# A change to a kernel

A Trainium2 kernel in raw Bass. Each change is traced through the code before it is run; then its result is given, and at the end why.

## The inputs

From the reference program:

~~~python
kernel_name = 'mk_cond_seq_d4_seqx_r4_e9a80c'
~~~

The reference program's inputs, by name, type and shape:

~~~text
x: float32 [4, 512, 288]
cond_1152: float32 [4, 288]
L0_cond_w_adaln: float32 [288, 1728]
L0_cond_b_adaln: float32 [1728]
L0_cond_w_qkv: float32 [288, 864]
L0_cond_b_qkv: float32 [864]
L0_cond_w_proj: float32 [288, 288]
L0_cond_b_proj: float32 [288]
L0_cond_w_gate: float32 [288, 4]
L0_cond_w1: float32 [4, 288, 1152]
L0_cond_b1: float32 [4, 1152]
L0_cond_w2: float32 [4, 1152, 288]
L0_cond_b2: float32 [4, 288]
L1_cond_W_qkv: float32 [288, 864]
L1_cond_b_qkv: float32 [864]
L1_cond_W_proj: float32 [288, 288]
L1_cond_b_proj: float32 [288]
L1_cond_W_fc1: float32 [288, 1152]
L1_cond_b_fc1: float32 [1152]
L1_cond_W_fc2: float32 [1152, 288]
L1_cond_b_fc2: float32 [288]
L1_cond_W_ada: float32 [288, 1728]
L1_cond_b_ada: float32 [1728]
L2_cond_P: float32 [288, 64]
L2_cond_W: float32 [2016, 288]
L2_cond_b: float32 [2016]
L3_cond_ln1_w: float32 [288]
L3_cond_ln1_b: float32 [288]
L3_cond_wq: float32 [288, 288]
L3_cond_wk: float32 [288, 288]
L3_cond_wv: float32 [288, 288]
L3_cond_wo: float32 [288, 288]
L3_cond_wo_b: float32 [288]
L3_cond_ln2_w: float32 [288]
L3_cond_ln2_b: float32 [288]
L3_cond_fc1_w: float32 [288, 1152]
L3_cond_fc1_b: float32 [1152]
L3_cond_fc2_w: float32 [1152, 288]
L3_cond_fc2_b: float32 [288]
L3_cond_ada_w: float32 [288, 1728]
L3_cond_ada_b: float32 [1728]
~~~

## The kernel

This version passes the check below. Parts that the changes do not touch are left out, as marked.

~~~python
from contextlib import ExitStack
import numpy as np
import concourse.bass as bass
from concourse import mybir
ALU = mybir.AluOpType
ACT = mybir.ActivationFunctionType
AX = mybir.AxisListType
F32 = mybir.dt.float32
F32R = mybir.dt.float32r
I32 = mybir.dt.int32
B, N, C = 4, 512, 288
NH = 16
HD = C // NH
HID = 4 * C
NE = 4
RD = 64
P = 128
TT = N // P
KC = 3
CW = C // KC
# ... lines 21 to 25 left out
AHEAD = 3
HG = 4
NG = NH // HG
# ... lines 29 to 31 left out
NU = TT * HG
SCALE = float(HD) ** -0.5
DOUBLINGS = 14
TAYLOR = 6
EPS = [1e-6, 1e-6, 1e-5]
NL = 3
MOD = 6 * C
COL_LN = QT
COL_FC = COL_LN + 4 * KC
# ... lines 41 to 56 stand in the diff
    prev, nxt = b > 0, b + 1 < B
    work = {(kt_, p): list(w) for kt_, p, w in (
        (0, "A", [("P", (4, None, 2, 3)[g])] if g != 1 else []), (1, "A", [("R", 1)]), (1, "B", [("on", -1)]), (2, "C", [("ot", 0)] if g == 0 else []),
        (3, "A", [("ot", 1)] if g == 0 else []), (3, "C", [("ot", 2)] if g == 0 else []))}
    own = {
        0: [(0, "B", [("LN1a", 0)]), (0, "C", [("V", 0)]), (1, "A", [("LN1b", 0)]), (1, "B", [("V", 1)]), (1, "C", [("LN1c", 0)]),
            (2, "A", [("V", 2), ("LN1d", 0)]), (2, "B", [("LN1e", 0)]), (2, "C", [("V", 3), ("LN1f", 0)]), (3, "A", [("LN1g", 0)]),
            (3, "B", [("LN1h", 0)])],
        1: [(0, "A", [("T1", 0)]), (0, "B", [("T1", 1)]), (0, "C", [("T1", 2)]), (1, "A", [("P", 0)]), (1, "B", [("P", 1), ("pj", 0)]),
            (1, "C", [("pj", 1)]), (2, "A", [("pj", 2), ("pj", 3)]), (2, "C", [("LN2a", 0)]), (3, "A", [("LN2b", 0)]), (3, "B", [("LN2c", 0)]),
            (3, "C", [("LN2d", 0)])],
        2: [(0, "A", [("LN2e", 0)]), (0, "B", [("LN2f", 0)]), (0, "C", [("LN2g", 0)]), (1, "A", [("LN2h", 0)]), (1, "C", [("T2", 0)]),
            (2, "A", [("T2", 1)]), (2, "C", [("T2", 2)]), (3, "B", [("lg", 0)])],
        3: [(1, "B", [("lt", 0)]), (2, "A", [("top2", 0)])],
# ... lines 71 to 74 left out
    for kind, arg in work.get((kt, place), []):
# ... lines 76 to 78 left out
            continue
        if kind in ("on", "ot") and g == 0 and not prev:
            continue
        if kind[:3] in ("T1", "LN1") and not nxt:
            continue
        if kind[:3] in ("pj", "T2", "LN2", "lg", "lt", "top") and not prev:
            continue
        if kind in ("lg", "lt", "top2") and l:
            continue
# ... lines 88 to 98 stand in the diff
    for g in range(NG):
        for kt in range(TT):
            tile(g, kt, (0, 1))
            others(g, kt, "A")
            tile(g, kt, (2, 3))
            others(g, kt, "B")
            pv(g, kt)
            others(g, kt, "C")
def banks_of_other_work():
# ... lines 108 to 113 left out
    for key in [("T2", c) for c in range(KC)] + [("lg", 0), ("lt", 0)]:
        table[("late", *key)] = SPARE
    for l in range(NL):
        for b in range(B):
            for g in range(NG):
                for kt in range(TT):
                    for place in "ABC":
                        for kind, arg in other_work(g, kt, place, l, b):
# ... lines 122 to 133 left out
def weights_at(j, first, last):
    return [k for k, at, when in ((0, 6, last), (1, 0, first), (2, 4, first)) if when and j == at]
# ... lines 136 to 140 left out
def kernel_body(nc, a, out):
    modd = nc.dram_tensor("mod_rows", [NL, B, MOD], F32).ap()
    qkd = nc.dram_tensor("qk_rows", [2 * NH, 2, HD, N], F32).ap()
    wpd = nc.dram_tensor("proj_rows", [NL, C, C], F32).ap()
    vd = nc.dram_tensor("skew_rows", [B, RD * RD], F32).ap()
    with ExitStack() as ctx:
        base = [nc.sbuf_base + 31 & ~31]
        def put(name, shape, dt, at):
            size = 4 * int(np.prod(shape[1:]))
            assert at + size <= nc.sbuf_usable_end, (name, at + size)
# ... lines 151 to 160 left out
        wfc, _ = put("wfc", [CW + 1, 2, KC, WF], F32, spare)
# ... lines 162 to 171 left out
        cols = keep("cols", [P, NL, NCOL])
        modcol = keep("modcol", [P, NL, 4, KC, B])
# ... lines 174 to 236 left out
        assert at <= shared
        gsb, _ = put("gsb", [B, 2, C], F32, region + 2 * 2 * NPAIR * N * 4)
        wf = (wfc[:, 0, :, :], wfc[:, 1, :, :])
# ... lines 240 to 242 left out
        names = """ld_const ld_x0 ld_x ld_cond ld_wf0 ld_wf1 ld_wf2 ld_wf3 ld_ada0 ld_ada1 ld_ada2 ld_skew ld_gate ld_wq ld_w ld_dense ld_wproj ld_p silu_done skew_zero
            skew_mm skew_out skew_stored0 skew_stored1 sk_tr sk_dve ex_mm ex_ev mod_mm gate_mm gate_cp mod_stored0 mod_stored1 mod_stored2 md_step
# ... lines 245 to 253 left out
        S = {n: ctx.enter_context(nc.semaphore(n)) for n in names}
        block = ctx.enter_context(nc.Block())
        def load_ada(eng, l):
            eng.dma_start(ada[0:CW, :, :], a["w_ada"][l][0:C].rearrange("(c p) n -> p c n", p=CW)).then_inc(S[f"ld_ada{l}"], 16)
            eng.dma_start(ada[CW:CW + 1, KC - 1, :], a["w_ada"][l][C:C + 1]).then_inc(S[f"ld_ada{l}"], 16)
        @block.sync
        def _(sp):
            sp.dma_start(silu[0:CW, :, :], a["condT"].rearrange("(c p) b -> p c b", p=CW)).then_inc(S["ld_cond"], 16)
            load_ada(sp, 0)
# ... lines 263 to 269 left out
            for dst, src in ((ident[:, :], a["ident"]), (cols[:, :, :], a["cols"]), (masks[:, :], a["masks"]), (onesr[:, :].bitcast(F32), a["ones"])):
                sp.dma_start(dst, src).then_inc(S["ld_const"], 16)
            load_attention_weights(0)
            for dst, src in ((lowmask[:, :, :, :], a["lowmask"]), (wgate[:, :, :], a["w_gate"].rearrange("c p e -> p c e"))):
                sp.dma_start(dst, src).then_inc(S["ld_const"], 16)
            for l in range(NL):
                def load_attention_gates():
                    sp.dma_start(gates[:, :, :], modd[l, :, 2 * C:3 * C].partition_broadcast(P)).then_inc(S["ld_gate"], 16)
# ... lines 278 to 286 left out
                def store_tile(i, tile):
# ... lines 288 to 291 left out
                    for part, done in enumerate(("hi_done", "lo_done")):
                        sp.wait_ge(S[done], i * QT + tile + 1)
                        sp.dma_start(qkd[o:o + QR[tile] // HD, part], qk[0:QR[tile], tile % 2, part, :].bitcast(F32)).then_inc(S[f"qk_st{tile % 2}"], 16)
                def stack(i, g):
                    if g == 0:
                        store_tile(i, 0)
                    store_tile(i, g + 1)
                    for tile in (g, g + 1):
                        sp.wait_ge(S[f"qk_st{tile % 2}"], stored(i, tile))
                    if i % B >= 2:
                        sp.wait_ge(S["st_mm"], NU * (NG * (i - 2) + g + 1))
                    o = 2 * HG * g
                    for to, row, src in ((qs, 0, qkd[o:o + HG]), (qs, 2 * HD, qkd[o:o + HG, 0:1]), (ks, 0, qkd[o + HG:o + 2 * HG, 0:1]),
                                         (ks, HD, qkd[o + HG:o + 2 * HG])):
                        for e in range(2):
                            part = src.rearrange("(p e) a d n -> e (a d) p n", e=2)[e]
                            at = HALF * e + row
                            sp.dma_start(to[at:at + part.shape[0], i % 2, 2 * g:2 * g + 2, :].bitcast(F32), part).then_inc(S[f"stack_ld{g}"], 16)
                def maxima(G, g):
                    sp.wait_ge(S["nmT_ready"], G + 1)
                    for row in range(2):
                        for e in range(2):
                            at = HALF * e + KMAX + row
                            sp.dma_start(qs[at:at + 1, G // NG % 2, 2 * g:2 * g + 2, :].bitcast(F32),
                                         nmT[HG * row + 2 * e:HG * row + 2 * e + 2, :].bitcast(F32)).then_inc(S[f"nm_ld{g % 2}"], 16)
# ... lines 317 to 326 stand in the diff
                    load_attention_gates()
                for b in range(B - 1):
# ... lines 329 to 335 stand in the diff
                            load_attention_gates()
                            sp.wait_ge(S["skew_zero"], 1)
                            for k in range(4):
                                o = slice(16 * k, 16 * k + 16)
                                sp.dma_start(skew[o, :, 16 * k:RD], vd.rearrange("b (i j) -> i b j", i=RD)[o, :, 16 * k:RD]).then_inc(S["ld_skew"], 16)
                        if g == 1:
                            maxima(b * NG + (G0 + g + 1), g + 1)
                        stack(b + (B * l + (g > 0)), (g + 3) % NG)
                        if g != 1:
                            maxima(b * NG + (G0 + g + 1), (g + 1) % NG)
                for g in range(NG - 1):
                    if g == 0:
                        stack(B * l + B - 1, NG - 1)
# ... lines 349 to 361 left out
                sp.dma_start(gates[:, :, :], modd[l, :, 5 * C:6 * C].partition_broadcast(P)).then_inc(S["ld_gate"], 16)
                load_bias(p)
                if l + 1 < NL:
# ... lines 365 to 372 left out
                            sp.wait_ge(S["evac_done"], TT * B * (p - 1) + TT)
                            load_bias(p)
            with sp.Fori(0, B) as b:
                sp.wait_ge(S["xm_done"], b * TT + (TT * B * (NE + 1) + TT))
                sp.dma_start(out.rearrange("b (t p) c -> p (b t) c", p=P)[:, bass.ds(b * TT, TT), :],
                             xres[:, bass.ds(b * TT, TT), :]).then_inc(S["out_done"], 16)
            sp.wait_ge(S["out_done"], 16 * B)
        @block.gpsimd
        def _(pool):
# ... lines 382 to 387 stand in the diff
            g.memset(neg, -1.0).then_inc(S["hh_init"], 1)
            g.memset(U[:, :, :], 0.0).then_inc(S["hh_init"], 1)
            g.memset(hmask[:, :], 1.0).then_inc(S["hh_init"], 1)
            g.memset(hones[:, :], 1.0).then_inc(S["hh_init"], 1)
            g.memset(hr[:, :], 0.0).then_inc(S["hh_init"], 1)
            pool.wait_ge(S["hh_init"], 6)
# ... lines 394 to 399 stand in the diff
                n[0] += 1
                ins.then_inc(S["hh_step"], 1)
                pool.wait_ge(S["hh_step"], n[0])
            def outer(row, w):
                step(g.tensor_tensor(hp[:, :, 0:w], row.unsqueeze(1).to_broadcast([CW, KC, w]),
                                     hvc[:, :].unsqueeze(2).to_broadcast([CW, KC, w]), ALU.mult))
                return hp[:, :, 0:w]
            def dots(M, v, j):
                w = RD - j
                prod = hp[:, :, 0:w]
                step(g.tensor_tensor(prod, M[:, :, j:RD], v.unsqueeze(2).to_broadcast([CW, KC, w]), ALU.mult))
# ... lines 411 to 442 left out
        def _(pe):
# ... lines 444 to 467 left out
            def modulation_gate(l, u, to):
# ... lines 469 to 472 left out
                ins.then_inc(S["gate_mm"], 1)
            def skew_rows(n, to):
                k, r, rows, j = SKEW[n]
                pe.wait_ge(S[f"ld_wf{k}"], 32)
                for c in range(KC):
                    kk = CW + (c == KC - 1)
                    ins = mm(ps[0:B, to, 0:rows * (RD - j)], silu[0:kk, c, :],
                             wf[k % 2][0:kk, c, r * RD:(r + rows) * RD].rearrange("p (i j) -> p i j", j=RD)[:, :, j:RD], start=(c == 0), stop=(c == KC - 1))
                ins.then_inc(S["skew_mm"], 1)
# ... lines 482 to 501 left out
            def attention_work(l, b, prev, nxt, reads):
                G, it = b * NG + B * NG * l, b + B * l
                when = [(l, b)]
                def bank_free(kind, key, sem, value):
                    n = BANK[when[0], kind, key]
                    if n in reads:
                        pe.wait_ge(S[reads[n][0]], reads[n][1])
                    reads[n] = (sem, value)
# ... lines 510 to 525 left out
                def turn_maxima(g):
                    n = bank_free("R", g % NG, "nmT_ready", G + (g + 1))
                    pe.wait_ge(S["nm_ready"], G + (g + 1))
# ... lines 529 to 531 left out
                def turn_values(g):
                    n = bank_free("on", g % NG, "on_ready", G + (g + 1))
                    pe.wait_ge(S["oc_done"], G + (g + 2))
# ... lines 535 to 544 left out
                def turn_layernorm(which, c, i):
                    ready, done, read = (("xn1_ready", "tr1_done", "h1r_done"), ("xn2_ready", "tr2_done", "h2_ready"))[which - 1]
# ... lines 547 to 553 left out
                    ins.then_inc(S[done], 1)
# ... lines 555 to 564 left out
                def gate_logits(i, bb):
                    n = bank_free("lg", 0, "lg_cp", i + 1)
                    pe.wait_ge(S["h2_ready"], i * KC + KC)
                    for c in range(KC):
                        ins = mm(ps[0:NE, n, :], wgate[:, c, :], h2T[:, c, bass.ds(bb * N, N)], start=(c == 0), stop=(c == KC - 1))
                    ins.then_inc(S["lg_mm"], 1)
                def turn_logits(i):
                    n = bank_free("lt", 0, "tk_in", i + 1)
                    wait_alone(pe, S["lg_cp"], i + 1, S["pe_passed"])
                    for t in range(TT):
# ... lines 575 to 581 stand in the diff
                def max_tiles(g, qt, which, first):
                    if qt == 0 and which[0] == 0:
                        pe.wait_ge(S[f"stack_ld{g % NG}"], 128 * (it + g // NG + 1))
                    for i in which:
                        u = NU * g + qt * HG + i
                        v = u - first
                        if u >= 3 or not isinstance(G, int) or G > 0:
                            pe.wait_ge(S["mx_done"], G * NU + (u - min(v, 2)))
                        h = (g % NG) * HG + HEAD[i]
# ... lines 591 to 594 left out
                def score_tiles(g, kt, which):
                    if kt == 0 and which[0] == 0:
                        pe.wait_ge(S[f"nm_ld{g % 2}"], G * 32 + 64 * (g // 2) + 64)
                        pe.wait_ge(S[f"ones_ld{b % 2}"], 32 * (l + 1))
                    for i in which:
                        h = g * HG + i
                        pe.wait_ge(S["exp_done"], G * NU + (NU * g + kt * HG + i + 1))
# ... lines 602 to 605 left out
                def value_products(g, kt):
                    pe.wait_ge(S["exp_done"], G * NU + (NU * g + kt * HG + HG + 2))
                    if kt == 0:
                        pe.wait_ge(S["oc_done"], G + (g + 1))
# ... lines 610 to 620 left out
                def others(g, kt, place):
                    for kind, arg in other_work(g, kt, place, l, b):
                        if kind == "P":
                            qk_tile(it + (g > 0), arg)
                        elif kind == "R":
                            turn_maxima(g + arg)
                        elif kind == "on":
                            turn_values(g + arg)
                        elif kind == "ot":
                            turn_tokens(arg, it - 1)
                        elif kind == "V":
                            v_tile(arg)
                        elif kind == "T1":
                            turn_layernorm(1, arg, it + 1)
                        elif kind == "pj":
                            projection(arg, it - 1)
                        elif kind == "T2":
                            turn_layernorm(2, arg, it - 1)
                        elif kind == "lg":
                            gate_logits(it - 1, b - 1)
                        elif kind == "lt":
                            turn_logits(it - 1)
                        elif kind == "HH":
                            reflect(arg)
                        elif kind == "M":
                            if arg[1] == 0:
                                pe.wait_ge(S[f"ld_ada{arg[0]}"], 32)
                            modulation_columns(*arg, bank_free("M", arg, "md_step", 3 * (2 * arg[0] + arg[1] + 1)))
                        elif kind == "G":
                            modulation_gate(*arg, bank_free("G", arg, "gate_cp", 2 * arg[0] + arg[1] + 1))
                        elif kind == "SK":
                            skew_rows(arg, bank_free("SK", arg, "skew_out", arg + 1))
                        elif kind == "X":
                            exponential(arg, bank_free("X", arg, "ex_ev" if arg else "sk_dve", arg + 1))
                def pv(g, kt):
                    if kt:
                        value_products(g, kt - 1)
                    elif g or prev:
                        value_products(g - 1, TT - 1)
                def all_read():
                    for sem, value in reads.values():
# ... lines 662 to 698 left out
                def late(j):
                    when[0] = "late"
                    for kind, arg in LATE.get(j, []):
                        if kind == "T2":
                            turn_layernorm(2, arg, it)
                        elif kind == "lg" and l == 0:
                            gate_logits(it, b)
                        elif kind == "lt" and l == 0:
# ... lines 707 to 730 left out
            def spare_free(reads, sem, value):
                if SPARE in reads:
                    pe.wait_ge(S[reads[SPARE][0]], reads[SPARE][1])
                reads[SPARE] = (sem, value)
            def mlp(p, b, first, prev, done, moe, reads, extra=None):
                it = b + B * p
                for j in range(NJ):
                    if j >= done:
                        fc1(p, first, it, j)
                    if j == 1 and prev:
# ... lines 741 to 748 stand in the diff
                        over_partitions(SPARE, 2 * RD)
                    if extra:
                        extra(j)
                fc2(p, first, it, NJ - 2)
            def rotation_matrices(j, reads):
                if j == 2:
                    pe.wait_ge(S["hh_up"], RD)
                    pe.wait_ge(S["setup_done"], 1)
                    spare_free(reads, "u_cp", 1)
                    for c in range(KC):
                        ins = tr(ps[0:RD, SPARE, c * CW:(c + 1) * CW], U[:, c, :], ident[0:CW, 0:CW])
                    ins.then_inc(S["u_tr"], 1)
                if 3 <= j < 3 + B:
                    spare_free(reads, "eu_cp", j - 2)
                    mm(ps[0:RD, SPARE, 0:C], GE[:, j - 3, :], hU[:, :], start=True, stop=True).then_inc(S["eu_mm"], 1)
# ... lines 764 to 789 left out
            for l in range(NL):
                if l == 2:
                    rotation()
                reads = {}
                attention_work(l, 0, False, True, reads)[0]()
                pe.wait_ge(S["ld_w"], 16 * (l + 1))
                attention_work(l, 0, False, True, reads)[1]()
                for b in range(1, B - 1):
                    attention_work(l, b, True, True, reads)[1]()
                last = attention_work(l, B - 1, True, False, reads)
                last[1]()
                last[2]()
# ... lines 802 to 815 stand in the diff
            A = nc.scalar.activation
            act.sem_inc(S["exp_done"], 2)
            act.sem_inc(S["oc_done"], 1)
            act.sem_inc(S["gh_done"], 3)
            act.dma_start(xres[:, 0:TT, :], a["x"][0].rearrange("(t p) c -> p t c", p=P)).then_inc(S["ld_x0"], 16)
            act.dma_start(xres[:, TT:B * TT, :], a["x"][1:B].rearrange("b (t p) c -> p (b t) c", p=P)).then_inc(S["ld_x"], 16)
            act.dma_start(wpd.rearrange("l (h d) n -> (l h) d n", d=HD), a["wproj"].rearrange("l g (h r) n -> (l g h) r n", r=32)[:, 0:HD, :]).then_inc(S["ld_dense"], 16)
            act.wait_ge(S["ld_cond"], 16)
            A(silu[0:CW, :, :], silu[0:CW, :, :], ACT.Silu).then_inc(S["silu_done"], 1)
            def qkv_weights_high(l):
# ... lines 826 to 837 stand in the diff
                    row = gsb[:, u, :]
                else:
                    row = tmpx[0:B, :]
                    if (l, u) != (1, 0):
                        act.wait_ge(S[f"mod_stored{l if u else l - 1}"], 16 if u else 32)
# ... lines 843 to 853 stand in the diff
                if n >= 2:
                    act.wait_ge(S[f"skew_stored{n % 2}"], 16 * (n // 2))
                A(vsb[:, n % 2, 0:rows * (RD - j)], ps[0:B, bank_, 0:rows * (RD - j)], ACT.Copy).then_inc(S["skew_out"], 1)
# ... lines 857 to 865 stand in the diff
            def hidden_tile(l, e, it, j):
                act.wait_ge(S["fc1_mm"], it * NJ + (j + 1))
                act.wait_ge(S["gl_done"], it * NJ + (j + 1))
                act.wait_ge(S["fc2_mm"], it * NJ + (j + 1))
                gelu, bias = ACT.Gelu if l == 2 else ACT.Gelu_apprx_tanh, cols[:, l, COL_FC + NJ * e + j:COL_FC + NJ * e + j + 1]
                A(gf[:, j % 3, :], bank(j % 3), gelu, bias=bias).then_inc(S["gf_done"], 1)
                A(gh[:, j % 3, :], bank(j % 3), gelu, bias=bias).then_inc(S["gh_done"], 1)
            def products_out(n, done, cols=2 * RD):
                act.wait_ge(S["hh_mm"], done + 1)
                A(hR[:, 0:cols], ps[0:CW, n, 0:cols], ACT.Copy).then_inc(S["hh_cp"], 1)
            def weights_high(p, k):
# ... lines 877 to 880 left out
                A(w1h[:, :, o], w1raw[:, 0:2, o], ACT.Copy).then_inc(S["hi_w"], 1)
                A(w1t[:, :], w1raw[:, 2, o], ACT.Copy).then_inc(S["hi_w"], 1)
                A(w2h[:, NJP * k:NJP * (k + 1), :], w2raw[:, NJP * k:NJP * (k + 1), :], ACT.Copy).then_inc(S["hi_w"], 1)
            def attention_work(l, b, prev, nxt):
                G, it = b * NG + B * NG * l, b + B * l
                when = [(l, b)]
                def high_part(i, tile):
# ... lines 888 to 891 left out
                    A(qk[0:rows, tile % 2, 0, :], ps[0:rows, BANK[when[0], "P", tile], :], ACT.Identity, bias=cols[0:rows, l, tile:tile + 1]).then_inc(S["hi_done"], 1)
                def maxima_out(g):
                    act.wait_ge(S["nm_tr"], G + (g + 1))
                    if not (isinstance(G, int) and G + g == 0):
                        act.wait_ge(S[f"nm_ld{(g - 1) % 2}"], G * 32 + 64 * ((g - 1) // 2) + 64)
                    A(nmT[:, :], ps[0:2 * HG, BANK[when[0], "R", g % NG], :], ACT.Copy).then_inc(S["nmT_ready"], 1)
                def layernorm_out(which, c, i, bb):
# ... lines 899 to 902 left out
                    else:
                        if i == 2:
                            act.wait_ge(S["setup_done"], 1)
                        dst = h2T[:, c, bass.ds(bb * N, N)]
                    A(dst, ps[:, BANK[when[0], f"T{which}", c], :], ACT.Identity, bias=modcol[:, l, 2 * which - 2, c, bass.ds(bb, 1)],
                      scale=modcol[:, l, 2 * which - 1, c, bass.ds(bb, 1)]).then_inc(S[("h1r_done", "h2_ready")[which - 1]], 1)
                def split_high(c, i):
                    act.wait_ge(S["h1r_done"], i * KC + (c + 1))
                    A(hTh[:, c, :], hTraw[:, c, :], ACT.Copy).then_inc(S["h1h_done"], 1)
                def tokens_out(c, i):
# ... lines 913 to 915 left out
                    A(oT[0:CW, c, :], ps[0:CW, BANK[when[0], "ot", c], :], ACT.Copy).then_inc(S["oT_ready"], 1)
                def sums_out(g):
                    act.wait_ge(S["pv_done"], G * TT + (TT * (g + 1) + 16))
                    if G + g:
                        act.wait_ge(S["on_tr"], G + g)
                    A(oc[:, :], bank(4), ACT.Copy).then_inc(S["oc_done"], 1)
                def exps(g, kt, which):
                    if not nxt and g == NG - 1 and kt == TT - 1 and which[0] == 0:
                        weights_high(0 if l == 0 else NE + l - 1, 0)
                    for i in which:
                        act.wait_ge(S["st_mm"], G * NU + (NU * g + kt * HG + i + 1))
                        act.wait_ge(S["pv_done"], G * TT + (TT * g + kt + 15))
                        A(pT[:, kt % 2 * HG + i, :], bank(2 + i % 2), ACT.Exp, scale=SCALE).then_inc(S["exp_done"], 1)
                def logits_out(i):
                    act.wait_ge(S["lg_mm"], i + 1)
                    A(lgT[:, :], ps[0:NE, BANK[when[0], "lg", 0], :], ACT.Copy).then_inc(S["lg_cp"], 1)
                def top2_exp(i):
# ... lines 933 to 939 stand in the diff
                        if kind == "HH":
                            reflect_out(arg)
                        elif kind == "G":
                            gate_out(*arg, BANK[when[0], "G", arg])
                        elif kind == "SK":
                            skew_out(arg, BANK[when[0], "SK", arg])
                        elif kind == "P":
                            high_part(it + (g > 0), arg)
                        elif kind == "R":
                            maxima_out(g + arg)
                        elif kind == "T1":
                            layernorm_out(1, arg, it + 1, b + 1)
                            split_high(arg, it + 1)
                        elif kind == "ot":
                            tokens_out(arg, it - 1)
                        elif kind == "T2":
                            layernorm_out(2, arg, it - 1, b - 1)
                        elif kind == "lg":
                            logits_out(it - 1)
                        elif kind == "top2":
# ... lines 960 to 983 left out
                def late(j):
                    when[0] = "late"
                    for kind, arg in LATE.get(j, []):
                        if kind == "T2":
                            layernorm_out(2, arg, it, b)
                        elif kind == "lg" and l == 0:
                            logits_out(it)
                        elif kind == "top2" and l == 0:
                            top2_exp(it)
                return start, steps, end, late
            def rotation_matrices_out(j):
                if j == 2:
                    act.wait_ge(S["u_tr"], 1)
                    A(hU[:, :], ps[0:RD, SPARE, 0:C], ACT.Copy).then_inc(S["u_cp"], 1)
                if 3 <= j < 3 + B:
                    act.wait_ge(S["eu_mm"], j - 2)
                    A(EUt[:, j - 3, :], ps[0:RD, SPARE, 0:C], ACT.Copy).then_inc(S["eu_cp"], 1)
            def mlp(l, e, p, b, first, last, done=0, extra=None):
                it = b + B * p
                for j in range(NJ):
                    for k in weights_at(j, first, last):
# ... lines 1005 to 1012 stand in the diff
                if l == 2:
                    for b in range(B):
                        for c in range(KC):
                            act.wait_ge(S["xt_tr"], b * KC + c + 1)
                            if b:
                                act.wait_ge(S["z_mm"], b)
                            A(xT[:, c, :], ps[0:CW, c, :], ACT.Copy).then_inc(S["xt_cp"], 1)
                        act.wait_ge(S["z_mm"], b + 1)
                        if b:
                            act.wait_ge(S["r_mm"], b * TT)
                        A(zT[:, :], ps[0:RD, 3, :], ACT.Copy).then_inc(S["z_cp"], 1)
# ... lines 1024 to 1031 left out
                last = attention_work(l, B - 1, True, False)
                last[1]()
                last[2]()
                passes = NE if l == 0 else 1
                for e in range(passes):
                    p = e if l == 0 else NE + l - 1
                    if e == 0:
                        mlp(l, e, p, 0, True, False, AHEAD, rotation_matrices_out if l == 1 else None)
                        mlp(l, e, p, 1, False, False, 0, last[3])
                        mlp(l, e, p, 2, False, False)
                    else:
                        mlp(l, e, p, 0, True, False)
                        with act.Fori(1, B - 1) as b:
                            mlp(l, e, p, b, False, False)
                    if e + 1 == passes and l + 1 < NL:
                        qkv_weights_high(l + 1)
                    mlp(l, e, p, B - 1, False, e + 1 < passes)
        @block.vector
        def _(dve):
# ... lines 1051 to 1056 left out
            def layernorm(which, i, b, eps, parts, xn_free=None):
# ... lines 1058 to 1065 left out
                for part in parts:
# ... lines 1067 to 1079 left out
                    if part == "g":
                        assert k[0] == LN_STEPS, k
# ... lines 1082 to 1117 left out
            def exponential_out(s, bank_):
# ... lines 1119 to 1140 left out
                elif k == 1:
# ... lines 1142 to 1153 left out
            def split_input(i, b):
# ... lines 1155 to 1158 left out
                for c in range(KC):
                    dve.wait_ge(S["hh_done"], i * KC + (c + 1))
                    src = h2T[:, c, bass.ds(b * N, N)]
                    if c < 2:
                        V.tensor_tensor(hl[:, c, :], src, hh[:, c, :].bitcast(F32), ALU.subtract).then_inc(S["hs_done"], 1)
                    else:
                        V.scalar_tensor_tensor(out=hl[:, c, :], in0=hh[:, c, :].bitcast(F32), scalar=masks[:, 0:1], in1=src,
# ... lines 1166 to 1175 left out
            def attention_work(l, b, prev, nxt):
                G, it = b * NG + B * NG * l, b + B * l
# ... lines 1178 to 1192 left out
                def maxima(g, qt, which, first):
                    for i in which:
                        dve.wait_ge(S["max_mm"], G * NU + (NU * g + qt * HG + i + 1))
                        V.tensor_reduce(mx[:, g % NG, qt, column(i):column(i) + 1], bank(MAX_BANKS[(NU * g + qt * HG + i - first) % 3]), AX.X, ALU.max).then_inc(S["mx_done"], 1)
                def negate(g):
                    dve.wait_ge(S["mx_done"], G * NU + NU * (g + 1))
                    V.tensor_scalar(nm[:, g % NG, :, 0:HG], mx[:, g % NG, :, :], -1.0, None, ALU.mult).then_inc(S["nh_done"], 1)
                    dve.wait_ge(S["nh_done"], G + (g + 1))
# ... lines 1201 to 1207 left out
                def normalise(g):
                    dve.wait_ge(S["on_tr"], G + (g + 1))
                    if G + g:
                        dve.wait_ge(S["on_ready"], G + g)
                    heads = ps[:, BANK[when[0], "on", g % NG], :].rearrange("p (t h r) -> p t h r", t=TT, h=HG)
                    V.reciprocal(rsm[:, :, :], heads[:, :, :, HD]).then_inc(S["rec_done"], 1)
                    dve.wait_ge(S["rec_done"], G + (g + 1))
                    if g == 0 and it:
                        dve.wait_ge(S["ot_tr"], it * KC)
                    o = g % NG * HG * HD
                    V.tensor_tensor(on[:, :, o:o + HG * HD].rearrange("p t (h d) -> p t h d", h=HG), heads[:, :, :, 0:HD],
                                    rsm[:, :, :].unsqueeze(3).to_broadcast([P, TT, HG, HD]), ALU.mult).then_inc(S["on_ready"], 1)
                def residual(t, i, bb):
                    dve.wait_ge(S["pj_mm"], i * TT + (t + 1))
                    V.tensor_tensor(tmpx[:, :], ps[:, BANK[when[0], "pj", t], 0:C], gate_row(bb), ALU.mult).then_inc(S["xa_g"], 1)
                    dve.wait_ge(S["xa_g"], i * TT + (t + 1))
                    V.tensor_tensor(xrow(bb, t), xrow(bb, t), tmpx[:, :], ALU.add).then_inc(S["xa_done"], 1)
                    dve.wait_ge(S["xa_done"], i * TT + (t + 1))
                def tiles(g, kt, which):
                    if not nxt and g == NG - 1 and kt == TT - 1 and which[0] == 0:
                        weights_low(0 if l == 0 else NE + l - 1, 0)
                        dve.wait_ge(S["h2_ready"], KC * (B * l + 1))
                        split_input(B * (0 if l == 0 else NE + l - 1), 0)
                    if g + 2 < NG or nxt:
                        maxima(g + 2, kt, which, 2 * NU)
                        if kt == TT - 1 and which[-1] == HG - 1:
                            negate(g + 2)
                def others(g, kt, place):
                    for kind, arg in other_work(g, kt, place, l, b):
                        if kind == "P":
                            low_part(it + (g > 0), arg)
                        elif kind == "T1":
                            split_h1(it + 1, arg)
                        elif kind == "on":
                            normalise(g + arg)
                        elif kind == "V":
                            v_out(arg)
                        elif kind[:3] == "LN1":
                            layernorm(1, it + 1, b + 1, EPS[l], kind[3], (S["tr2_done"], it * KC + KC))
                        elif kind == "pj":
                            residual(arg, it - 1, b - 1)
                        elif kind[:3] == "LN2":
                            layernorm(2, it - 1, b - 1, EPS[l], kind[3], (S["tr1_done"], it * KC + (2 * KC if nxt else KC)))
                        elif kind == "M":
                            modulation_columns_out(*arg, BANK[when[0], "M", arg])
                        elif kind == "X":
                            exponential_out(arg, BANK[when[0], "X", arg])
                        elif kind == "top2":
# ... lines 1256 to 1283 left out
                def late(j):
                    for kind, arg in LATE.get(j, []):
                        if kind == "top2" and l == 0:
                            top2(b, SPARE)
                return start, steps, end, norm, late
            def top2(b, lt_bank):
# ... lines 1290 to 1316 left out
                assert k[0] == 9, k
# ... lines 1318 to 1323 left out
            def add_mlp(l, e, i, b, t):
                dve.wait_ge(S["evac_done"], i * TT + (TT + t + 1))
                src = tmp[:, t, :]
                if l == 0:
                    V.scalar_tensor_tensor(out=src, in0=src, scalar=cw[:, bass.ds(b * TT + t, 1), e:e + 1].rearrange("p a n -> p (a n)"),
                                           in1=gate_row(b), op0=ALU.mult, op1=ALU.mult).then_inc(S["gm_done"], 1)
                else:
                    V.tensor_tensor(src, src, gate_row(b), ALU.mult).then_inc(S["gm_done"], 1)
                dve.wait_ge(S["gm_done"], i * TT + (t + 1))
                V.tensor_tensor(xrow(b, t), xrow(b, t), src, ALU.add).then_inc(S["xm_done"], 1)
            def mlp(l, e, p, b, prev, next_batch, first, last, ahead=False, done=0, extra=None):
                it = b + B * p
                for j in range(NJ):
                    for k in weights_at(j, first, last):
                        weights_low(p + (k == 0), k)
                    if j == NJ - 1 and next_batch is not None:
                        split_input(it + 1, next_batch)
                    if ahead and j < 8:
                        if j == 0:
                            dve.wait_ge(S["xm_done"], TT * B * (NE - 1) + TT)
                        layernorm(1, B * (l + 1), 0, EPS[l + 1], "abcdefgh"[j])
                    if extra:
                        extra(j)
                    if j >= done:
                        hidden_low(it, j)
                    if prev is not None:
                        if j == 1:
                            bias_out(prev[0], it - 1)
                        if 2 <= j < 2 + TT:
                            add_mlp(l, prev[1], it - 1, prev[2], j - 2)
            for l in range(NL):
# ... lines 1355 to 1358 left out
                            V.tensor_tensor(xres[:, b * TT + t, :], xres[:, b * TT + t, :], ps[:, 4 + t, 0:C], ALU.add).then_inc(S["xr_done"], 1)
                        if b < 2:
                            dve.wait_ge(S["xr_done"], TT)
                            layernorm(1, B * l, 0, EPS[l], ("abcd", "efgh")[b])
                if l:
                    dve.wait_ge(S["xm_done"], TT * B * (NE + l - 1))
                    V.memset(oT[CW:CW + 2, KC - 1, :], 1.0).then_inc(S["oT_ones"], 1)
                attention_work(l, 0, False, True)[0]()
                dve.wait_ge(S["ld_w"], 16 * (l + 1))
                if l == 0:
                    dve.wait_ge(S["ld_x"], 16)
                attention_work(l, 0, False, True)[1]()
                dve.wait_ge(S["ld_gate"], 32 * l + 16)
                for b in range(1, B - 1):
                    attention_work(l, b, True, True)[1]()
                last = attention_work(l, B - 1, True, False)
                last[1]()
                last[2]()
                dve.wait_ge(S["h2_ready"], KC * (B * l + B - 1))
                passes = NE if l == 0 else 1
                for e in range(passes):
                    p = e if l == 0 else NE + l - 1
                    if e == 0:
                        mlp(l, e, p, 0, None, 1, True, False, False, AHEAD, last[3])
                        dve.wait_ge(S["ld_gate"], 32 * l + 32)
                        dve.wait_ge(S["ld_b2"], 16 * (p + 1))
                        mlp(l, e, p, 1, (p, e, 0), 2, False, False, False, 0, last[4])
                        dve.wait_ge(S["h2_ready"], KC * B * (l + 1))
                        mlp(l, e, p, 2, (p, e, 1), 3, False, False)
                    else:
                        dve.wait_ge(S["ld_b2"], 16 * (p + 1))
                        mlp(l, e, p, 0, (p - 1, e - 1, B - 1), 1, True, False)
                        with dve.Fori(1, B - 1) as b:
                            mlp(l, e, p, b, (p, e, b - 1), b + 1, False, False)
                    if e + 1 == passes and l + 1 < NL:
                        qkv_weights_low(l + 1)
                    mlp(l, e, p, B - 1, (p, e, B - 2), 0 if e + 1 < passes else None, False, e + 1 < passes,
# ... lines 1396 to 1399 left out
def kernel(**inputs):
# ... lines 1401 to 1427 left out
    cols = np.zeros((P, NL, NCOL), f)
    for l in range(NL):
# ... lines 1430 to 1436 left out
    w_skew = np.zeros((C + 1, RD * RD), f)
    w_skew[:C, iu * RD + ju] = x["L2_cond_W"].T
    w_skew[C, iu * RD + ju] = x["L2_cond_b"]
# ... lines 1440 to 1447 left out
    arrays = {
        "x": x["x"], "condT": x["cond_1152"].T, "w_gate": chunks(x["L0_cond_w_gate"], 1),
        "w_ada": np.stack([np.concatenate([w, b[None]], 0) for w, b in zip(ada_w, ada_b)]),
        "w_skew": w_skew, "P": x["L2_cond_P"], "cols": cols,
        "wqkv": np.stack([chunks(by_group(w), REP) for w in qkv_w]), "wproj": np.stack([split_heads(w, b) for w, b in zip(proj_w, proj_b)]),
        "vbias": np.stack([qb[2 * C:] for qb in qkv_b]),
        "w1": np.stack([chunks(w, REP) for w in (*x["L0_cond_w1"], x["L1_cond_W_fc1"], x["L3_cond_fc1_w"])]),
# ... lines 1455 to 1465 left out
~~~

## The check

Each version is built for the chip and then run in the instruction-level simulator with its race detector on. The run must end, and the outputs must be finite and agree with the reference within bounds. A version can fail by a data race, a semaphore race, a deadlock, NaN or inf, wrong values, a read of memory that it has not written, or a refusal by the build. The simulator fills memory that was never written with NaN and refuses most reads of bytes that still belong to an earlier tile.

## Change 1, to the kernel above

~~~diff
--- before.py
+++ after.py
@@ -41,16 +41,18 @@
 NCOL = COL_FC + NE * NJ
 LN_STEPS = 20
 FWD_KT = (0, 2)
-FWD_J = (2, 6)
-FWD_AT = B * NG * len(FWD_KT)
-assert FWD_AT + NE * B * len(FWD_J) == RD and B * NG * TT == RD
+FWD_J = ((1, 4, 7), (1, 4, 7), (2, 6), (2, 6))
+FWD_AT = (B - 1) * NG * len(FWD_KT)
+def reflections_before(e):
+    return FWD_AT + B * sum(len(FWD_J[i]) for i in range(e))
+assert reflections_before(NE) == RD and B * NG * TT == RD
 RSQRT_MAGIC = 0x5F3759DF
 WF = 16 * RD
 SKEW = ((0, 0, 8, 0), (0, 8, 8, 0), (1, 0, 8, 16), (1, 8, 8, 16), (2, 0, 16, 32), (3, 0, 16, 48))
-SKEW_AT = [(2, 2, "A"), (2, 2, "C"), (2, 3, "A"), (2, 3, "C"), (3, 2, "A"), (3, 3, "A")]
-EXP_AT = NG * TT + 1
+SKEW_AT = [(0, 3, kt, "C") for kt in range(TT)] + [(1, 0, 2, "A"), (1, 0, 3, "A")]
+EXP_AT = NG * TT + 2 * TT
 MOD_AT = {(0, 0, "C"): [("M", (1, 0))], (0, 1, "C"): [("M", (1, 1))], (0, 2, "C"): [("G", (1, 0))], (0, 3, "A"): [("G", (1, 1))],
-          (1, 1, "C"): [("M", (2, 0))], (1, 2, "C"): [("M", (2, 1))], (1, 3, "A"): [("G", (2, 0))], (1, 3, "C"): [("G", (2, 1))]}
+          (1, 2, "C"): [("M", (2, 0))], (1, 3, "C"): [("M", (2, 1))], (2, 0, "C"): [("G", (2, 0))], (2, 1, "A"): [("G", (2, 1))]}
 SPARE = 3
 LATE = {0: [("T2", 0)], 1: [("T2", 1)], 3: [("T2", 2)], 4: [("lg", 0)], 5: [("lt", 0)], 6: [("top2", 0)]}
 def other_work(g, kt, place, l, b):
@@ -88,11 +90,11 @@
         out.append((kind, arg))
     if l == 0 and b == 0:
         out.extend(MOD_AT.get((g, kt, place), []))
-    if l == 0 and b == 0 and (g, kt, place) in SKEW_AT:
-        out.append(("SK", SKEW_AT.index((g, kt, place))))
+    if l == 0 and (b, g, kt, place) in SKEW_AT:
+        out.append(("SK", SKEW_AT.index((b, g, kt, place))))
     if l == 0 and place == "A" and 0 <= (b * NG + g) * TT + kt - EXP_AT <= TAYLOR - 1 + DOUBLINGS:
         out.append(("X", (b * NG + g) * TT + kt - EXP_AT))
-    if place == "B" and (l == 0 and kt in FWD_KT or l == 1):
+    if place == "B" and (l == 0 and b and kt in FWD_KT or l == 1):
         out.append(("HH", g * TT + kt if l else g * len(FWD_KT) + FWD_KT.index(kt)))
     return out
 def walk(tile, others, pv):
@@ -317,10 +319,10 @@
                 G0 = NG * B * l
                 stack(B * l, 0)
                 stack(B * l, 1)
+                stack(B * l, 2)
                 sp.wait_ge(S["oT_ones"], l + 1)
                 put_ones(0)
                 maxima(G0, 0)
-                stack(B * l, 2)
                 put_ones(1)
                 if l:
                     sp.wait_ge(S[f"mod_stored{l}"], 32)
@@ -329,7 +331,7 @@
                     for g in range(NG):
                         if l == 0 and b == 0 and g == 2:
                             load_projection(0)
-                        if l == 0 and b == 1 and g == 0:
+                        if l == 0 and b == 1 and g == 1:
                             for u in range(2):
                                 sp.wait_ge(S[f"skew_stored{u}"], 3 * 16)
                             sp.wait_ge(S["mod_stored0"], 32)
@@ -382,6 +384,10 @@
             g = nc.gpsimd
             pool.dma_start(hA[:, :, :], a["P"].rearrange("(c p) d -> p c d", p=CW)).then_inc(S["ld_p"], 16)
             g.memset(skew[:, :, :], 0.0).then_inc(S["skew_zero"], 1)
+            def load_wf(k):
+                src = a["w_skew"][:, k * WF:(k + 1) * WF]
+                pool.dma_start(wf[k % 2][0:CW, :, :], src[0:C].rearrange("(c p) n -> p c n", p=CW)).then_inc(S[f"ld_wf{k}"], 16)
+                pool.dma_start(wf[k % 2][CW:CW + 1, KC - 1, :], src[C:C + 1]).then_inc(S[f"ld_wf{k}"], 16)
             pool.wait_ge(S["ld_const"], 16 * 6)
             half, neg, nrm, sg, den = (hs[:, i:i + 1] for i in range(5))
             g.memset(half, 0.5).then_inc(S["hh_init"], 1)
@@ -394,6 +400,16 @@
             g.tensor_copy(U[0:RD, 0, :], ident[0:RD, 0:RD]).then_inc(S["hh_init"], 1)
             g.affine_select(hmask[:, :], hmask[:, :], [[-1, RD]], ALU.is_ge, 0.0, 0, 1).then_inc(S["hh_init"], 1)
             pool.wait_ge(S["hh_init"], 8)
+            pool.wait_ge(S["gate_mm"], 2)
+            load_ada(pool, 1)
+            pool.wait_ge(S["gate_mm"], 4)
+            load_ada(pool, 2)
+            pool.wait_ge(S["gate_mm"], 6)
+            load_wf(0)
+            load_wf(1)
+            pool.wait_ge(S["skew_mm"], 4)
+            load_wf(2)
+            load_wf(3)
             pool.wait_ge(S["ld_p"], 16)
             n = [0]
             def step(ins):
@@ -575,7 +591,7 @@
                         ins = tr(ps[:, n, t * NE:(t + 1) * NE], lgT[:, t * P:(t + 1) * P], ident[0:NE, 0:NE])
                     ins.then_inc(S["lg_tr"], 1)
                 def reflect(s):
-                    done = b * (FWD_AT // B) + s if l == 0 else b * (RD // B) + (RD + s)
+                    done = (b - 1) * NG * len(FWD_KT) + s if l == 0 else b * (RD // B) + (RD + s)
                     n = bank_free("HH", s, "hh_cp", done + 1)
                     wait_alone(pe, S["hh_ready"], done + 1, S["pe_passed"])
                     over_partitions(n, (2 - l) * RD)
@@ -741,8 +757,8 @@
                         fc2(p - first, False, it - 1, NJ - 1)
                     if j >= 2:
                         fc2(p, first, it, j - 2)
-                    if moe and j in FWD_J:
-                        s = it * len(FWD_J) + (FWD_AT + FWD_J.index(j))
+                    if moe is not None and j in FWD_J[moe]:
+                        s = b * len(FWD_J[moe]) + (reflections_before(moe) + FWD_J[moe].index(j))
                         if reads is not None:
                             spare_free(reads, "hh_cp", s + 1)
                         wait_alone(pe, S["hh_ready"], s + 1, S["pe_passed"])
@@ -802,14 +818,15 @@
                 for e in range(NE if l == 0 else 1):
                     p = e if l == 0 else NE + l - 1
                     if e == 0:
-                        mlp(p, 0, True, False, AHEAD, l == 0, reads, lambda j: rotation_matrices(j, reads) if l == 1 else None)
-                        mlp(p, 1, False, True, 0, l == 0, reads, last[3])
-                        mlp(p, 2, False, True, 0, l == 0, reads)
-                        mlp(p, 3, False, True, 0, l == 0, reads)
+                        moe = e if l == 0 else None
+                        mlp(p, 0, True, False, AHEAD, moe, reads, lambda j: rotation_matrices(j, reads) if l == 1 else None)
+                        mlp(p, 1, False, True, 0, moe, reads, last[3])
+                        mlp(p, 2, False, True, 0, moe, reads)
+                        mlp(p, 3, False, True, 0, moe, reads)
                         continue
-                    mlp(p, 0, True, True, 0, l == 0, None)
+                    mlp(p, 0, True, True, 0, e, None)
                     with pe.Fori(1, B) as b:
-                        mlp(p, b, False, True, 0, l == 0, None)
+                        mlp(p, b, False, True, 0, e, None)
                 fc2(p, False, B * p + B - 1, NJ - 1)
         @block.scalar
         def _(act):
@@ -826,12 +843,6 @@
                 act.wait_ge(S["ld_wq"], 16 * (l + 1))
                 A(wqh[:, :, :], wqraw[:, 0:2, :], ACT.Copy).then_inc(S["wq_hi"], 1)
                 A(wqt[:, :], wqraw[:, 2, :], ACT.Copy).then_inc(S["wq_hi"], 1)
-            def load_ada_next(l):
-                load_ada(act, l)
-            def load_wf(k):
-                src = a["w_skew"][:, k * WF:(k + 1) * WF]
-                act.dma_start(wf[k % 2][0:CW, :, :], src[0:C].rearrange("(c p) n -> p c n", p=CW)).then_inc(S[f"ld_wf{k}"], 16)
-                act.dma_start(wf[k % 2][CW:CW + 1, KC - 1, :], src[C:C + 1]).then_inc(S[f"ld_wf{k}"], 16)
             def gate_out(l, u, bank_):
                 act.wait_ge(S["gate_mm"], 2 * l + u + 1)
                 if l == 0:
@@ -843,11 +854,6 @@
                 A(row, ps[0:B, bank_, 0:C], ACT.Copy).then_inc(S["gate_cp"], 1)
                 act.wait_ge(S["gate_cp"], 2 * l + u + 1)
                 act.dma_start(modd[l, :, (3 * u + 2) * C:(3 * u + 3) * C], row).then_inc(S[f"mod_stored{l}"], 16)
-                if u and l + 1 < NL:
-                    load_ada_next(l + 1)
-                elif u:
-                    load_wf(0)
-                    load_wf(1)
             def skew_out(n, bank_):
                 k, r, rows, j = SKEW[n]
                 act.wait_ge(S["skew_mm"], n + 1)
@@ -857,9 +863,6 @@
                 act.wait_ge(S["skew_out"], n + 1)
                 act.dma_start(vd.rearrange("b (i j) -> b i j", j=RD)[:, 16 * k + r:16 * k + r + rows, j:RD],
                               vsb[:, n % 2, 0:rows * (RD - j)].rearrange("b (i j) -> b i j", j=RD - j)).then_inc(S[f"skew_stored{n % 2}"], 16)
-                if n == 3:
-                    load_wf(2)
-                    load_wf(3)
             qkv_weights_high(0)
             gate_out(0, 0, 3)
             gate_out(0, 1, 4)
@@ -933,7 +936,7 @@
                     act.wait_ge(S["tk_in"], i + 1)
                     A(tk[:, 1, :, :], tk[:, 1, :, :], ACT.Exp).then_inc(S["tk_exp"], 1)
                 def reflect_out(s):
-                    done = b * (FWD_AT // B) + s if l == 0 else b * (RD // B) + (RD + s)
+                    done = (b - 1) * NG * len(FWD_KT) + s if l == 0 else b * (RD // B) + (RD + s)
                     products_out(BANK[when[0], "HH", s], done, (2 - l) * RD)
                 def others(g, kt, place):
                     for kind, arg in other_work(g, kt, place, l, b):
@@ -1005,8 +1008,8 @@
                         weights_high(p + (k == 0), k)
                     if j >= done:
                         hidden_tile(l, e, it, j)
-                    if l == 0 and j in FWD_J:
-                        products_out(SPARE, it * len(FWD_J) + (FWD_AT + FWD_J.index(j)))
+                    if l == 0 and j in FWD_J[e]:
+                        products_out(SPARE, b * len(FWD_J[e]) + (reflections_before(e) + FWD_J[e].index(j)))
                     if extra:
                         extra(j)
             for l in range(NL):
~~~

### Trace

1. The diff, hunk by hunk.
- Constants: `FWD_J` becomes one tuple per expert and `FWD_AT` becomes 24. `SKEW_AT` gains a batch index, with its last two entries in batch 1. `EXP_AT` becomes 24, and the layer-2 M and G work moves later.
- `other_work`: SK is keyed by (b, g, kt, place). Layer-0 HH runs only for b ≥ 1.
- SP prologue: `stack(B * l, 2)` moves ahead of `put_ones(0)` and `maxima(G0, 0)`.
- SP loop: the skew block (waits on `skew_stored0/1` and `mod_stored0`, the gates load, the skew loads) moves from b=1, g=0 to b=1, g=1.
- Pool: `load_wf` is defined there. `load_ada` 1 and 2 and `load_wf` 0 to 3 are issued behind `gate_mm` 2, 4, 6 and `skew_mm` 4. They touch `ada`, `wfc`, `ld_ada*` and `ld_wf*`.
- PE and ACT `reflect`: new `done` formula.
- PE and ACT `mlp`: new reflection index, and on PE the `moe` argument is now the expert index or None.
- ACT: the loads are removed from `gate_out` and `skew_out`.

2. Reflection counts. Layer-0 attention gives (4-1)*4*2 = 24. The experts give 4*3 + 4*3 + 4*2 + 4*2 = 40, and 24+40 = 64 = RD, so the assert holds. In attention, b=1, s=0 gives done 0 and b=3, s=7 gives 16+7 = 23. Expert 0, b=0, j=1 gives 24. Expert 1, b=0 gives 36, expert 2 gives 48, and expert 3, b=3, j=6 gives 56+6+1 = 63. ACT uses the same expression with `e`. For l=1 PE receives `moe` None, and ACT tests `l == 0` first. The numbering is contiguous on both engines.

3. Could the Pool loads overwrite `ada` while it is being read? `load_ada(pool, 1)` follows `gate_mm` ≥ 2 and `load_ada(pool, 2)` follows ≥ 4. In `MOD_AT`, both M items of a layer precede that layer's G items on PE. The Trainium skill's TensorE page says matmuls start and complete in program order, so `gate_mm` at 4 covers the M(1, ·) reads. The order of M and G in the preamble is in left-out lines. `load_wf(2)` and `load_wf(3)` follow `skew_mm` ≥ 4, after SK 0 to 3 have read both halves. The removed ACT instructions carried waits on `gate_cp` and `skew_out`, which guard ACT's own rows; those waits stay in place for the stores.

4. Can Pool stall PE? PE's first `hh_ready` wait is now at (b=1, g=0, kt=0, "B"). Pool must first pass `gate_mm` 6. In the new `MOD_AT`, G(2,1) stands at (2,1,"A") of batch 0. `skew_mm` 4 comes at (b=0, g=3, kt=3, "C"). Both precede PE's first HH, so Pool gets through without needing batch 1.

5. SP prologue. `stack(B*l, 2)` stores tiles 2 and 3 of batch 0 and waits for `hi_done`/`lo_done` up to tile 3, now ahead of `maxima(G0, 0)`. Whether PE's preamble produces tile 3 before it needs `nm_ld0` depends on the left-out `start` lines. This stays open; nothing printed decides it.

6. The moved skew block: who needs its DMAs, and what does it wait for? At b=1, g=1 SP executes `sp.wait_ge(S[f"skew_stored{u}"], 3 * 16)` for u=0 and 1. Each store adds 16 to `skew_stored{n % 2}`, so the waits need n = 0, 2, 4 and n = 1, 3, 5. All six SK items must therefore be stored. By `SKEW_AT`, n=4 is at (b=1, g=0, kt=2, "A") and n=5 at (b=1, g=0, kt=3, "A"). Before the change the last one was at batch 0, (3,3,"A").

7. After those waits SP issues `load_attention_gates()`, which increments `ld_gate` by 16. For l=0 the earlier call is under `if l:`, so this is the first `ld_gate` increment. The counts confirm that there is no other: each layer has one attention load and one `5 * C` load, 32 in all, and the vector engine waits for `32 * l + 16` and `32 * l + 32`.

8. The reader on the vector engine: after `attention_work(l, 0, False, True)[1]()` it executes `dve.wait_ge(S["ld_gate"], 32 * l + 16)`, and only then enters `for b in range(1, B - 1)`. With l=0 the vector engine needs `ld_gate` ≥ 16 before any batch-1 instruction. The diff leaves this line alone.

9. Can PE reach SK 4 and SK 5 with the vector engine stopped there? In batch 1, G = 4 and NU = 16. During g=0, PE makes the maxima tiles of group 2, matching the vector engine's `maxima(g + 2, kt, which, 2 * NU)`. At kt=0, i=3: u = 35 and v = 35 - 32 = 3. The wait is `mx_done` ≥ 64 + (35 - 2) = 97. By the end of batch 0 the vector engine has done group indices 0 to 5, or 6*16 = 96. The 97th increment is the first `tensor_reduce` of batch 1, behind the `ld_gate` wait. i=0, 1 and 2 need only 96 and pass. i=3 lies in `tile(0, 0, (2, 3))`, ahead of kt=2, place "A". The caller's `first` for PE is in left-out lines. The three-bank rotation makes it the same 32, and at kt=2 PE is eight tiles in, so some `mx_done` above 96 is needed first in any case.

10. The cycle closes. The vector engine waits for `ld_gate` 16 from SP. SP waits for `skew_stored0/1` ≥ 48. ACT's `skew_out(4)` waits for `skew_mm` ≥ 5. PE stops at `mx_done` ≥ 97, which the vector engine owes. `skew_stored0` and `skew_stored1` each stand at 32. Each engine's stream is in order, so no schedule avoids it. In the old code the six SK items ended in batch 0, which needs no gates, so the same waits were met.

11. Remaining places. Exponential items run from index 24 to 24+19 = 43, that is b=1, g=2 to b=2, g=2, kt=3, inside layer 0. Where their buffers lie is left out. The new Pool DMAs are plain copies without a cast, legal on that queue.

12. Weighing. The circle of step 10 is certain and is met at the start of layer 0's batch 1. The open point of step 5 could at most be another stall, also in the deadlock class. No earlier data race or wrong value shows in the printed lines. The forecast is a hang: the gates load now sits behind skew work that itself needs the vector engine past its gates wait.

Verdict before the run: it deadlocks (chance of passing: 3 in 100).

### Result

The version deadlocked.

~~~text
DeadlockException: Deadlock detected!
simulate(): machine quiescent with 20 timeline(s) still parked — deadlock:
  core 0 I-1397: parked on SemWait { wait: SyncWait { sync_type: semaphore, id: 212, ant_name: Some("hh_cp"), wait_mode: sem_ge_imm, wait_value: Some(1), wait_reg: None }, receive_overhead_ns: 35 }
  core 0 I-15983: parked on SemWait { wait: SyncWait { sync_type: semaphore, id: 211, ant_name: Some("hh_mm"), wait_mode: sem_ge_imm, wait_value: Some(1), wait_reg: None }, receive_overhead_ns: 8 }
  core 0 I-20708: parked on SemWait { wait: SyncWait { sync_type: semaphore, id: 112, ant_name: Some("ld_gate"), wait_mode: sem_ge_imm, wait_value: Some(16), wait_reg: None }, receive_overhead_ns: 11 }
[cut]
~~~

## Trying a fix

Step 10 found it. `ld_gate` at 16 is the vector engine's wait ahead of batch 1; `hh_mm` and `hh_cp` at 1 follow from PE stopped before its first reflection. Gates are first needed by `residual` at (1,1,"B"), so the wait belongs there, after the skew items.

~~~diff
--- before.py
+++ after.py
@@ -1222,4 +1222,6 @@
                                     rsm[:, :, :].unsqueeze(3).to_broadcast([P, TT, HG, HD]), ALU.mult).then_inc(S["on_ready"], 1)
                 def residual(t, i, bb):
+                    if t == 0 and bb == 0:
+                        dve.wait_ge(S["ld_gate"], 32 * l + 16)
                     dve.wait_ge(S["pj_mm"], i * TT + (t + 1))
                     V.tensor_tensor(tmpx[:, :], ps[:, BANK[when[0], "pj", t], 0:C], gate_row(bb), ALU.mult).then_inc(S["xa_g"], 1)
@@ -1372,5 +1374,4 @@
                     dve.wait_ge(S["ld_x"], 16)
                 attention_work(l, 0, False, True)[1]()
-                dve.wait_ge(S["ld_gate"], 32 * l + 16)
                 for b in range(1, B - 1):
                     attention_work(l, b, True, True)[1]()
~~~

The vector engine can now run group 0 of batch 1, so PE reaches both skew items at kt 2 and 3, and SP loads the gates before `residual` first reads them. That wait stays ahead of every attention residual in each layer. The risks are a left-out buffer overlap that the old early wait ordered, and a fault in the moved Pool loads or exponential work that the deadlock hid. Chance of passing: 82 in 100.

The patched version passed the check.

The run confirms that moving the vector engine's `ld_gate` wait closes the deadlock; the patched version was not run on a chip. The patch cures the fault: the gates load stays behind the skew waits, and `residual` still waits before `gate_row` is read. It adds no order and gives up no part of the change. The left-out buffer overlap and the hidden fault that the forecast feared did not show.

## Why change 1 failed

Step 10 leaves out a shorter circle. At b=1, g=0, SP must run `stack(1, 3)` before it reaches the moved load. That calls `store_tile(1, 4)` and waits for `lo_done`, which the vector engine supplies through `low_part(1, 4)` in batch 1, at g=0, kt=0, "A". The vector engine is still waiting for the gates there. The body of `low_part` and the rest of the report are left out, so that SP stops at this wait is read from the printed calls and names. The circle through the skew items lies behind this one.

Before the change the load stood at g=0, ahead of `stack(1, 3)`, and all six skew items ended in batch 0, so it needed nothing from the vector engine's batch 1.

The rule comes from the code: each engine's stream stops at an unmet wait. These are real semaphore waits, so a chip would hang too.

The trace in hindsight. Steps 7 to 9 decided it: the vector engine's unchanged `ld_gate` wait against the moved load. Step 10 is false in "SP waits for `skew_stored0/1` ≥ 48": SP stops sooner, in `stack(1, 3)` on `lo_done` for item 1, tile 4. Also false there is "ACT's `skew_out(4)` waits for `skew_mm` ≥ 5": ACT is parked at `hh_mm` ≥ 1, at (1,0,0,"B"), before `skew_out(4)`. These two waits would close a circle too, but are not reached, so step 12 is false in "is met at the start of layer 0's batch 1".

Step 5 is false in "stores tiles 2 and 3 of batch 0": `stack(B*l, 2)` stores only tile 3 and waits for the stores of both, since `stack(B*l, 1)` has already stored tile 2. Step 5's doubt is settled: the patched version keeps that order and passed. Step 9 took `first` = 32 without the left-out lines, and the parked `hh_mm` wait fits it.

To carry over. When a DMA issue moves later in one engine's stream, list every wait it now stands behind, including those inside helpers such as `stack`, and check that none needs work that an engine does only after its own wait for that DMA.
